# A change to a kernel

A Trainium2 kernel in raw Bass. Each change is traced through the code before it is run; then its result is given, and at the end why.

## The inputs

The reference program's inputs, by name, type and shape:

~~~text
x: float32 [6250, 256]
src: int32 [200000]
dst: int32 [200000]
L0_gnn_W_P_w: float32 [256, 128]
L0_gnn_W_P_b: float32 [128]
L0_gnn_W_pos: float32 [1, 128]
L0_gnn_q1: float32 [128, 128]
L0_gnn_k1: float32 [128, 128]
L0_gnn_v1: float32 [128, 128]
L0_gnn_ln1_s: float32 [128]
L0_gnn_ln1_b: float32 [128]
L0_gnn_q2: float32 [128, 128]
L0_gnn_k2: float32 [128, 128]
L0_gnn_v2: float32 [128, 128]
L0_gnn_ln2_s: float32 [128]
L0_gnn_ln2_b: float32 [128]
L0_gnn_inv_w: float32 [128, 256]
L0_gnn_inv_b: float32 [256]
L0_mix_w_norm1: float32 [256]
L0_mix_w_qkv: float32 [256, 768]
L0_mix_w_out: float32 [256, 256]
L0_mix_b_out: float32 [256]
L0_mix_w_norm2: float32 [256]
L0_ffn_W_gat: float32 [256, 16]
L0_ffn_att_src: float32 [4, 4]
L0_ffn_att_dst: float32 [4, 4]
L0_ffn_b_gat: float32 [16]
L0_ffn_ln_gamma: float32 [16]
L0_ffn_ln_beta: float32 [16]
L0_ffn_W1: float32 [4, 256, 512]
L0_ffn_b1: float32 [4, 512]
L0_ffn_W2: float32 [4, 512, 256]
L0_ffn_b2: float32 [4, 256]
L0_ffn_edge_index: int32 [2, 131072]
~~~

## The kernel

This version passes the check below. Parts that the changes do not touch are left out, as marked.

~~~python
from contextlib import ExitStack, contextmanager
import numpy as np
import concourse.bass as bass
from concourse import mybir
ALU = mybir.AluOpType
ACT = mybir.ActivationFunctionType
AX = mybir.AxisListType.X
AXY = mybir.AxisListType.XY
F32 = mybir.dt.float32
BF16 = mybir.dt.bfloat16
F16 = mybir.dt.float16
I32 = mybir.dt.int32
LANES = 128
PAIR = 2
NODE_TILE = 125
WIDTH = 20
BLOCK = 2 * WIDTH
BUCKETS = 50
RUN = 16
SPANS = 3
SLOTS_F = SPANS * RUN
OWN = 8192
GROUP = 4
SLOTS = 4
# ... lines 25 to 40 left out
class Graph:
    def __init__(self, nc, name, key, other, edges, parts, nodes):
# ... lines 43 to 54 left out
        self.edge_tiles = PAIR * self.pairs
        self.chunks = -(-(self.edge_tiles + SLOTS_F) // LANES)
        self.table = nc.dram_tensor(f"{name}_table", [LANES * LANES * self.chunks], F32, kind="Internal").ap()
# ... lines 58 to 66 left out
def sem_set(nc, ctx, prefix, names):
    handles = ctx.enter_context(semaphores(nc, [f"{prefix}_{n}" for n in names]))
    return dict(zip(names, handles))
def constants(nc, ctx):
    def sb(name, shape, dt=F32):
        return ctx.enter_context(nc.sbuf_tensor(name, shape, dt))
# ... lines 73 to 76 left out
    c.ident16 = sb("ident16", [LANES, LANES], BF16)
# ... lines 78 to 110 left out
def sort_constants(nc, st, pairs):
    def sb(name, shape, dt=F32):
        return st.enter_context(nc.sbuf_tensor(f"sort_{name}", shape, dt))
# ... lines 114 to 124 left out
    s.prev, s.same, s.before = (sb(n, [LANES, GROUPS]) for n in ("prev", "same", "before"))
    with semaphores(nc, ["sort_const_steps"]) as (ready,), nc.Block() as block:
        @block.gpsimd
        def _(pool):
# ... lines 129 to 150 left out
            def keep(mask, rule, pattern, base, by):
                chain(pool.affine_select(out=mask[:], in_=mask[:], compare_op=rule, fill=0.0, base=base,
                                         pattern=pattern, channel_multiplier=by))
# ... lines 154 to 161 left out
def sort_edges(nc, c, s, g):
    p, n, blocks = g.parts, g.groups, g.blocks
    rows = SPANS * LANES
    with ExitStack() as st:
        def sb(name, shape, dt=F32):
            return st.enter_context(nc.sbuf_tensor(f"{g.name}_{name}", shape, dt))
# ... lines 168 to 198 left out
        ps_a, ps_b, ps_c = psum("ps_a", 2), psum("ps_b", 2), psum("ps_c", 1)
# ... lines 200 to 235 left out
        def _(dve):
# ... lines 237 to 308 left out
            for k in range(blocks):
                last = dve.tensor_scalar(past[:, k, :], s.row_no[0:BUCKETS + 1], row0_t[:, 2 * k:2 * k + 1], None,
# ... lines 311 to 366 left out
        def _(act):
            for k in range(blocks):
# ... lines 369 to 372 left out
                act.copy(slot[:, k % 2], slot_i[:, k % 2]).then_inc(m["slot16"], 1)
        @block.tensor
        def _(pe):
# ... lines 376 to 392 left out
            pe.transpose(ps_b[0:BUCKETS, 3 * n:4 * n], tile0[:, 1:], c.ident[0:n, 0:n]).then_inc(m["turned"], 1)
# ... lines 394 to 399 left out
            for a in range(2):
                half = g.pairs // 2
# ... lines 402 to 444 left out
def unpack(nc, st, c, g):
    g.idx = st.enter_context(nc.sbuf_tensor(f"{g.name}_idx", [LANES, g.edge_tiles], I32))
    g.loc = st.enter_context(nc.sbuf_tensor(f"{g.name}_loc", [LANES, g.edge_tiles], BF16))
    per = 4
    rounds = -(-g.edge_tiles // (per * LANES))
    with ExitStack() as us:
# ... lines 451 to 456 left out
        m = sem_set(nc, us, f"{g.name}_un", ["lists_in", "turned", "steps", "taken", "row_ready", "rows_out"])
        block = us.enter_context(nc.Block())
        @block.sync
        def _(sp):
            sp.dma_start(lists[:], g.table.rearrange("(q p l) -> p q l", p=LANES, l=LANES)).then_inc(m["lists_in"], 16)
# ... lines 462 to 475 left out
        def _(dve):
# ... lines 477 to 481 left out
            for r in range(rounds):
# ... lines 483 to 489 left out
                last = dve.tensor_scalar(g.loc[:, a:b], near_r, 1.0, None, ALU.subtract)
# ... lines 491 to 497 left out
def wait(eng, sem, value):
    if not isinstance(value, int) or value > 0:
        eng.wait_ge(sem, value)
# ... lines 501 to 517 left out
def edge_steps(eng, total, parts, beside=None, last=0):
    lags = [lag for lag, _ in parts]
    for n in range(-max(lags), max(total - min(lags), last)):
        for lag, part in parts:
            k = n + lag
            if 0 <= k < total:
                part(k, k // SLOTS, k % SLOTS)
        if beside is not None:
            beside(n)
def node_steps(eng, total, parts):
    pipeline(eng, total, 2, parts)
def load_local(sp, g, local, sems, used, beside=None, last=0):
    def part(k, r, j):
        wait(sp, used, (k - SLOTS) + 1)
        sp.nop(nofuse=True)
# ... lines 533 to 537 left out
def gather_rows(pool, g, rows, source, gathered, used, also=None):
    for k in range(g.edge_tiles // GROUP):
        j = k % SLOTS
        for read in (used, also):
            if read is not None:
                wait(pool, read, (k - SLOTS) + 1)
        for e in range(GROUP):
            t = k * GROUP + e
            pool.indirect_dma_start(rows(j, e), None, source,
                                    bass.IndirectOffsetOnAxis(ap=g.idx[:, t:t + 1], axis=0))\
                .then_inc(gathered[j], 16)
# ... lines 549 to 551 left out
def attend(nc, c, name, g, qs, kv, acc, mix=None):
    with ExitStack() as st:
        def sb(n, shape, dt=F32):
            return st.enter_context(nc.sbuf_tensor(f"{name}_{n}", shape, dt))
# ... lines 556 to 567 left out
        m = sem_set(nc, st, name, ["tiles_in", "one_hots", "near_hots", "q_ready", "prods",
                                   "dots", "clips", "exps", "weighted", "summed", "added"])
        m["gathered"] = c.gathered[name]
        m["local_in"] = st.enter_context(semaphores(nc, [f"{name}_local_in{j}" for j in range(SLOTS)]))
        total = g.edge_tiles // GROUP
        side = Mix(nc, c, st=st, **mix) if mix else None
        last = side.last if side else 0
# ... lines 575 to 578 left out
        def _(sp):
            sp.dma_start(tile_of[:], g.pair_tile.rearrange("(a n) -> a n", a=1)).then_inc(m["tiles_in"], 16)
# ... lines 581 to 587 left out
        def _(pe):
            pe.wait_ge(m["tiles_in"], 16)
# ... lines 590 to 598 left out
            def add_up(k, r, j):
                pe.wait_ge(m["weighted"], k + 1)
                pe.wait_ge(m["one_hots"], k + 1)
                wait(pe, m["added"], 2 * (k - 2) + 2)
# ... lines 603 to 619 left out
        def _(dve):
            dve.wait_ge(m["tiles_in"], 16)
            def dots(k, r, j):
                dve.wait_ge(m["q_ready"], k + 1)
                dve.wait_ge(m["gathered"][j], (r + 1) * (16 * GROUP))
# ... lines 625 to 628 left out
            def one_hot(k, r, j):
                wait(dve, m["summed"], (k - SLOTS) + 1)
# ... lines 631 to 638 left out
            def sum_dots(k, r, j):
                dve.wait_ge(m["prods"], k + 1)
                wait(dve, m["clips"], k - 1)
                dve.tensor_reduce(dots_sb[:, j % 2, :], prod[:].rearrange("p (h d) -> p h d", d=HEAD),
                                  AX, ALU.add).then_inc(m["dots"], 1)
# ... lines 644 to 654 left out
            def add_sums(k, r, j):
                dve.wait_ge(m["summed"], k + 1)
                for p in range(GROUP // PAIR):
                    t = node_tile(dve, k * (GROUP // PAIR) + p)
                    a = at(acc, t)
                    wait(dve, m["added"], 2 * k + p)
                    dve.tensor_tensor(a, a, ps_sum[j % 2][0:NODE_TILE, p * 256:p * 256 + SUMS], ALU.add)\
                        .then_inc(m["added"], 1)
            edge_steps(dve, total, [(0, dots), (2, near_hot), (0, sum_dots), (-1, weigh), (0, clip), (1, one_hot),
                                    (-2, add_sums)], side and (lambda n: side.vector(dve, n)), last)
GIN = 256
# ... lines 666 to 673 left out
MIX_PACE, MIX_BATCH, MIX_RING = 8, 5, 7
class Mix:
    def __init__(self, nc, c, ins, st, X, mean, rstd, mean_rstd, mix_rstd, key_values, key_sums):
        def sb(n, shape, dt=F32):
            return st.enter_context(nc.sbuf_tensor(f"mix_{n}", shape, dt))
        def psum(n):
            return st.enter_context(nc.psum_tensor(f"mix_{n}", [LANES, 512], F32))
        self.c, self.ins, self.X, self.tiles, self.two = c, ins, X, X.shape[1], KC * NODE_TILE
# ... lines 682 to 692 left out
        self.ps_t, self.ps_q, self.ps_o, self.ps_h = (psum(n) for n in ("ps_t", "ps_q", "ps_o", "ps_h"))
        self.m = sem_set(nc, st, "mix", ["w_in", "w_ready", "normed", "turned", "turned_sb", "q_ps", "q_copied",
# ... lines 695 to 697 left out
        self.last = MIX_PACE * (self.tiles - 1) + 21 + MIX_BATCH
    def tile_at(self, n, offset):
        t, late = divmod(n - offset, MIX_PACE)
# ... lines 701 to 705 left out
        m, ins = self.m, self.ins
# ... lines 707 to 713 left out
    def vector(self, dve, n):
# ... lines 715 to 736 left out
        if t is not None:
            dve.wait_ge(m["o_ps"], t + 1)
            wait(dve, m["o_ready"], t)
            dve.tensor_scalar(self.den[:], self.ps_o[:, two:2 * two], 1e-6, None, ALU.add).then_inc(m["den"], 1)
# ... lines 741 to 745 left out
        if t is not None:
            dve.wait_ge(m["inverse"], t + 1)
            wait(dve, m["h_ps"], t)
            dve.tensor_tensor(self.o[:], self.ps_o[:, 0:two], self.den[:], ALU.mult).then_inc(m["o_ready"], 1)
        t = self.tile_at(n, 15)
        if t is not None:
# ... lines 752 to 754 left out
            dve.tensor_tensor(h, h, self.ps_h[0:NODE_TILE, 0:GIN], ALU.add).then_inc(m["h_out"], 1)
# ... lines 756 to 763 left out
        if t is not None:
            dve.wait_ge(m["squared"], t + 1)
            dve.tensor_reduce(at2(self.ms, t), self.square[:], AX, ALU.add).then_inc(m["ms"], 1)
# ... lines 767 to 826 left out
    def scalar(self, act, n):
        m = self.m
        t = self.tile_at(n, 4)
        if t is not None:
            act.wait_ge(m["turned"], t + 1)
            wait(act, m["q_ps"], t)
            act.copy(self.xT[:], self.ps_t[:, 0:self.two].rearrange("p (c n) -> p c n", c=KC))\
                .then_inc(m["turned_sb"], 1)
        t = self.tile_at(n, 6)
        if t is not None:
            act.wait_ge(m["q_ps"], t + 1)
            wait(act, m["q_ready"], t)
            act.copy(self.q_raw[:], self.ps_q[:, 0:self.two]).then_inc(m["q_copied"], 1)
        t = self.tile_at(n, 8)
        if t is not None:
            act.wait_ge(m["q_min"], t + 1)
            act.activation(self.q[:], self.q[:], ACT.Exp).then_inc(m["q_exped"], 1)
        t = self.tile_at(n, 14)
        if t is not None:
            wait(act, m["scaled"], t + 1 - MIX_RING)
            act.nop(nofuse=True)
            wait(act, m["stepped"], t + 1 - MIX_RING)
            act.nop(nofuse=True)
            act.activation(self.H[:, t % MIX_RING], self.X[:, t], ACT.Identity, scale=at2(self.rstd, t),
                           bias=at2(self.mean_rstd, t)).then_inc(m["h_base"], 1)
        b = self.batch_at(n, 18)
        if b is not None:
            a = b * MIX_BATCH
            act.wait_ge(m["ms"], a + MIX_BATCH)
            act.activation(self.ms[:, a:a + MIX_BATCH], self.ms[:, a:a + MIX_BATCH], ACT.Sqrt, scale=1.0 / GIN,
                           bias=self.c.eps6[0:NODE_TILE, :]).then_inc(m["root"], 1)
FH, EXPERTS = 4, 4
FE = FH * EXPERTS
SPLIT = 3
ROW = FE + FH + SPLIT * FH // 2
# ... lines 862 to 867 left out
def enter(nc, c, ins, X, E, qs, kv, acc, mean, rstd, mean_rstd, mix_rstd, key_values, key_sums):
# ... lines 869 to 872 left out
    with ExitStack() as st:
        def sb(n, shape, dt=F32):
            return st.enter_context(nc.sbuf_tensor(f"enter_{n}", shape, dt))
# ... lines 876 to 895 left out
        m = sem_set(nc, st, "enter", ["w_in", "w_ready", "cleared", "chain", "var_ready", "std_ready", "ms_ready",
# ... lines 897 to 912 left out
        def _(sp):
# ... lines 914 to 916 left out
            rows = kv.rearrange("(t p) d -> t p d", p=NODE_TILE)
            for t in range(tiles):
                sp.wait_ge(m["kv_copied"], t + 1)
                sp.nop(nofuse=True)
                sp.dma_start(rows[t], kv_sb[:, t % 2, :]).then_inc(stored[t % 2], 16)
# ... lines 922 to 928 left out
        def _(dve):
            chain = Chain(dve, m["chain"])
            dve.memset(v[:, :, :, LANES:LANES + 1], 1.0).then_inc(m["w_ready"], 1)
            def statistics(t):
                if t % CHUNK == 0:
                    dve.wait_ge(x_in[t // CHUNK], 16)
                last = dve.bn_stats(stats[:, t], X[:, t])
# ... lines 936 to 1053 left out
        def _(act):
# ... lines 1055 to 1068 left out
            def copy_turned(t, h):
                act.wait_ge(m["turned"], t + 1)
                wait(act, m["projected"], t - 1)
                act.copy(xT[:, h], turned_ps.rearrange("p (c n) -> p c n", c=KC)).then_inc(m["turned_sb"], 1)
            def copy_mix_kv(t, h):
# ... lines 1074 to 1078 left out
                act.activation(v[:, h, :, 0:LANES],
                               ps_kv[h][0:NODE_TILE, GIN:2 * GIN].rearrange("p (c n) -> p c n", c=KC), ACT.Identity,
                               scale=at2(ratio, t)).then_inc(m["v_copied"], 1)
            def copy_kv(t, h):
                act.wait_ge(m["qkv"], t + 1)
                act.copy(qs[:, t], ps_p[0:NODE_TILE, 0:D]).then_inc(m["q_copied"], 1)
                wait(act, stored[h], t // 2 * 16)
                act.nop(nofuse=True)
                act.copy(kv_sb[:, h, :], ps_p[0:NODE_TILE, D:3 * D]).then_inc(m["kv_copied"], 1)
# ... lines 1088 to 1110 left out
class Norm:
    def __init__(self, nc, c, name, st, acc, E, scale, shift):
        def sb(n, shape):
            return st.enter_context(nc.sbuf_tensor(f"{name}_{n}", shape, F32))
        self.c, self.acc, self.E, self.scale, self.shift = c, acc, E, scale, shift
# ... lines 1116 to 1118 left out
        self.m = sem_set(nc, st, name, ["w_in", "var_ready", "root_ready", "normed"])
# ... lines 1120 to 1122 left out
    def vector(self, dve, chain, i):
# ... lines 1124 to 1136 left out
        dve.tensor_reduce(var, self.tmp[:], AX, ALU.add).then_inc(m["var_ready"], 1)
# ... lines 1138 to 1144 left out
    def scalar(self, act, i):
        m, a = self.m, slice(i * CHUNK, (i + 1) * CHUNK)
        act.wait_ge(m["var_ready"], i + 1)
        act.activation(self.var[:, a], self.var[:, a], ACT.Sqrt, scale=1.0 / D, bias=self.c.eps6[0:NODE_TILE, :])\
            .then_inc(m["root_ready"], 1)
def between(nc, c, ins, acc, E, qs, kv):
    tiles = E.shape[1]
    chunks = tiles // CHUNK
    with ExitStack() as st:
        def sb(n, shape, dt=F32):
            return st.enter_context(nc.sbuf_tensor(f"between_{n}", shape, dt))
# ... lines 1156 to 1162 left out
        m = sem_set(nc, st, "between", ["w_in", "chain", "cleared", "turned", "turned_sb", "qkv", "q_copied",
# ... lines 1164 to 1167 left out
        def _(sp):
# ... lines 1169 to 1171 left out
            rows = kv.rearrange("(t p) d -> t p d", p=NODE_TILE)
            for t in range(tiles):
                sp.wait_ge(m["kv_copied"], t + 1)
                sp.nop(nofuse=True)
                sp.dma_start(rows[t], kv_sb[:, t % 2, :]).then_inc(stored[t % 2], 16)
# ... lines 1177 to 1208 left out
        def _(act):
            def copy_turned(t, h):
                act.wait_ge(m["turned"], t + 1)
                wait(act, m["qkv"], t - 1)
                act.copy(ET[:, h, :], ps_t[h][:, 0:NODE_TILE]).then_inc(m["turned_sb"], 1)
            def copy_qkv(t, h):
                act.wait_ge(m["qkv"], t + 1)
                act.copy(qs[:, t], ps_p[h][0:NODE_TILE, 0:D]).then_inc(m["q_copied"], 1)
                wait(act, stored[h], t // 2 * 16)
                act.nop(nofuse=True)
                act.copy(kv_sb[:, h, :], ps_p[h][0:NODE_TILE, D:3 * D]).then_inc(m["kv_copied"], 1)
# ... lines 1220 to 1229 left out
def leave(nc, c, ins, acc, E, X, mean, rstd, row, a_dst, best, table, x_rows, x_turned, layer):
    tiles = E.shape[1]
    chunks = tiles // CHUNK
    with ExitStack() as st:
        def sb(n, shape, dt=F32):
            return st.enter_context(nc.sbuf_tensor(f"leave_{n}", shape, dt))
# ... lines 1236 to 1249 left out
        m = sem_set(nc, st, "leave", ["w_in", "chain", "turned", "turned_sb", "x_ps", "added", "var_ready",
# ... lines 1251 to 1255 left out
        def _(sp):
# ... lines 1257 to 1271 left out
            sp.wait_ge(m["rows"], 1)
            sp.dma_start(table.rearrange(TILE_ROWS, p=NODE_TILE), row[:]).then_inc(m["stored"], 16)
# ... lines 1274 to 1278 left out
        def _(pe):
# ... lines 1280 to 1285 left out
            def times_inv(t, h):
                pe.wait_ge(m["turned_sb"], t + 1)
                wait(pe, m["added"], t - 1)
# ... lines 1289 to 1317 left out
        def _(act):
            def copy_turned(t, h):
                act.wait_ge(m["turned"], t + 1)
                wait(act, m["x_ps"], t - 1)
                act.copy(ET[:, h, :], ps_t[h][:, 0:NODE_TILE]).then_inc(m["turned_sb"], 1)
# ... lines 1323 to 1333 left out
            def h_out(t, h):
                act.wait_ge(m["h_ps"], t + 1)
                act.copy(row[:, t, 0:FE], ps_h[h][0:NODE_TILE, 0:FE]).then_inc(m["h_out"], 1)
# ... lines 1337 to 1354 left out
        def _(dve):
            chain = Chain(dve, m["chain"])
            normal.vector(dve, chain, 0)
            for i in range(chunks):
                a = slice(i * CHUNK, (i + 1) * CHUNK)
                for t in range(i * CHUNK, (i + 1) * CHUNK + 1):
                    if t < (i + 1) * CHUNK:
                        dve.wait_ge(m["x_ps"], t + 1)
                        dve.tensor_tensor(X[:, t], X[:, t], ps_x[t % 2][0:NODE_TILE, 0:GIN], ALU.add)\
                            .then_inc(m["added"], 1)
                    if t > i * CHUNK:
                        dve.wait_ge(m["added"], t)
                        last = dve.bn_stats(stats[:, t - 1], X[:, t - 1])
                chain(last)
# ... lines 1369 to 1373 left out
                chain(dve.tensor_scalar(var[:, a], var[:, a], 1.0 / GIN, None, ALU.mult))
# ... lines 1375 to 1379 left out
                                         op0=ALU.mult, op1=ALU.mult).then_inc(m["stats"], 1)
                if i + 1 < chunks:
                    normal.vector(dve, chain, i + 1)
            dve.wait_ge(m["h_out"], tiles)
            dve.wait_ge(m["w_in"], 80)
            for n, sums in ((0, row[:, :, FE:FE + FH]), (1, a_dst[:])):
                chain(dve.tensor_tensor(tmp[:], row[:, :, 0:FE], over(att[:, n, :], tiles), ALU.mult))
                chain(dve.tensor_reduce(sums, tmp[:].rearrange("p t (h e) -> p t h e", e=EXPERTS), AX, ALU.add))
            parts = row[:, :, FE + FH:ROW].bitcast(BF16)
            split3(dve, chain, [parts[:, :, n * FH:(n + 1) * FH] for n in range(SPLIT)], row[:, :, FE:FE + FH], rest[:])
            dve.tensor_copy(best[:], row[:, :, FE:FE + FH]).then_inc(m["rows"], 1)
def neighbour_max(nc, c, g, table, best, src_sb, layer):
    with ExitStack() as st:
        def sb(n, shape, dt=F32):
            return st.enter_context(nc.sbuf_tensor(f"max_{n}", shape, dt))
# ... lines 1395 to 1410 stand in the diff
        topped = [m["topped0"], m["topped1"], m["topped2"], m["topped3"]]
        m["gathered"] = c.gathered["max"]
        m["local_in"] = st.enter_context(semaphores(nc, [f"max_local_in{j}" for j in range(SLOTS)]))
        total = g.edge_tiles // GROUP
        layer.buffers(st)
        block = st.enter_context(nc.Block())
        @block.sync
        def _(sp):
            sp.dma_start(tile_of[:], g.pair_tile.rearrange("(a n) -> a n", a=1)).then_inc(m["tiles_in"], 16)
            layer.load_x(sp, 0)
            load_local(sp, g, local, m, m["far_ready"], lambda n: layer.sync(sp, n), layer.last)
# ... lines 1422 to 1429 stand in the diff
                pe.wait_ge(m["gathered"][j], (r + 1) * (16 * GROUP))
# ... lines 1431 to 1446 stand in the diff
        def _(act):
            def copy_a(k, r, j):
# ... lines 1449 to 1480 stand in the diff
                    t = dve.value_load(tile_of[0:1, bass.ds(k * (GROUP // PAIR) + p, 1)], min_val=0,
                                       max_val=g.tiles - 1)
                    wait(dve, m["maxed"], 2 * k + p)
                    dve.tensor_tensor(at(best, t), at(best, t), top[:, j % 2, p, :], ALU.max).then_inc(m["maxed"], 1)
            edge_steps(dve, total, [(1, far_of), (0, tops), (-1, maxes)], lambda n: layer.vector(dve, n), layer.last)
def router_weights(nc, c, row, a_dst, best, node_info, gacc):
    tiles = row.shape[1]
    with ExitStack() as st:
        def sb(n, shape):
            return st.enter_context(nc.sbuf_tensor(f"self_{n}", shape, F32))
        info = sb("info", [NODE_TILE, tiles, 2 * FH])
        rest = sb("rest", [NODE_TILE, tiles, 2 * FH])
        own = sb("own", [NODE_TILE, tiles, FH])
        m = sem_set(nc, st, "self", ["chain", "own_ready", "exp_ready"])
        block = st.enter_context(nc.Block())
        @block.vector
        def _(dve):
            chain = Chain(dve, m["chain"])
            top = info[:, :, FH:2 * FH]
            chain(dve.tensor_tensor(top, best[:], a_dst[:], ALU.add))
            chain(dve.scalar_tensor_tensor(out=top, in0=top, scalar=0.2, in1=top, op0=ALU.mult, op1=ALU.max))
            chain(dve.tensor_tensor(own[:], row[:, :, FE:FE + FH], a_dst[:], ALU.add))
            chain(dve.scalar_tensor_tensor(out=own[:], in0=own[:], scalar=0.2, in1=own[:], op0=ALU.mult, op1=ALU.max))
            dve.tensor_tensor(own[:], own[:], top, ALU.subtract).then_inc(m["own_ready"], 1)
# ... lines 1505 to 1507 left out
            for h in range(FH):
                last = dve.tensor_tensor(gacc[:, :, h * EXPERTS:(h + 1) * EXPERTS],
                                         row[:, :, h * EXPERTS:(h + 1) * EXPERTS],
                                         gacc[:, :, FE + h:FE + h + 1].broadcast_to([NODE_TILE, tiles, EXPERTS]), ALU.mult)
            chain(last)
        @block.scalar
        def _(act):
            act.wait_ge(m["own_ready"], 1)
            act.activation(gacc[:, :, FE:FE + FH], own[:], ACT.Exp).then_inc(m["exp_ready"], 1)
WIDE = 8
SPLIT_SUMS = SPLIT * (FE + FH)
def neighbour_sum(nc, c, g, src_sb, node_info, gacc, ans):
    pairs = WIDE // PAIR
    with ExitStack() as st:
        def sb(n, shape, dt=F32):
            return st.enter_context(nc.sbuf_tensor(f"gs_{n}", shape, dt))
# ... lines 1524 to 1537 left out
        m = sem_set(nc, st, "gs", ["tiles_in", "cleared", "one_hots", "near_hots", "fetched", "info", "sums", "leaky",
# ... lines 1539 to 1541 left out
        total = g.edge_tiles // WIDE
        block = st.enter_context(nc.Block())
        def steps(eng, pieces):
# ... lines 1545 to 1548 left out
        def _(sp):
            sp.dma_start(tile_of[:], g.pair_tile.rearrange("(a n) -> a n", a=1)).then_inc(m["tiles_in"], 16)
# ... lines 1551 to 1561 left out
        def _(pool):
            def weigh(k, r, j):
                pool.wait_ge(m["exps"], k + 1)
                pool.tensor_tensor(vals[:, j % 2, :, 0:FE].rearrange("p e (h x) -> p e h x", h=FH),
                                  src_of(k)[:, :, 0:FE].rearrange("p e (h x) -> p e h x", h=FH),
                                  vals[:, j % 2, :, FE:FE + FH].unsqueeze(3)
                                  .broadcast_to([LANES, WIDE, FH, EXPERTS]), ALU.mult).then_inc(m["weighted"], 1)
# ... lines 1569 to 1578 left out
        def _(pe):
            pe.wait_ge(m["tiles_in"], 16)
# ... lines 1581 to 1594 left out
            def add_up(k, r, j):
                pe.wait_ge(m["split"], k + 1)
                pe.wait_ge(m["one_hots"], k + 1)
                wait(pe, m["added"], pairs * (k - 2) + pairs)
# ... lines 1599 to 1607 left out
        def _(act):
            def exps(k, r, j):
                act.wait_ge(m["less"], k + 1)
                wait(act, m["split"], k - 1)
                act.activation(vals[:, j % 2, :, FE:FE + FH], e_sb[:, j % 2], ACT.Exp).then_inc(m["exps"], 1)
            def high(k, r, j):
                act.wait_ge(m["weighted"], k + 1)
                wait(act, m["summed"], k - 1)
                act.copy(parts[:, j % 2, :, 0, :], vals[:, j % 2]).then_inc(m["high"], 1)
            def middle(k, r, j):
                act.wait_ge(m["rest"], k + 1)
                act.copy(parts[:, j % 2, :, 1, :], rest[:, j % 2]).then_inc(m["middle"], 1)
            steps(act, [(-1, middle), (0, exps), (0, high)])
        @block.vector
        def _(dve):
# ... lines 1623 to 1625 left out
            dve.wait_ge(m["tiles_in"], 16)
            def gather_info(k, r, j):
                dve.wait_ge(m["fetched"], k + 1)
                wait(dve, m["less"], k - 1)
                dve.tensor_reduce(info[:, j % 2], ps_n[j % 2][:, 0:WIDE * SPLIT * 2 * FH]
                                  .rearrange("p (e n f) -> p e f n", e=WIDE, n=SPLIT), AX, ALU.add).then_inc(m["info"], 1)
# ... lines 1632 to 1636 left out
            def one_hot(k, r, j):
                wait(dve, m["summed"], (k - 4) + 1)
                dve.tensor_tensor(hot[:, j], node_no[:], g.loc[:, bass.ds(k * WIDE, WIDE)].unsqueeze(2)
                                  .broadcast_to([LANES, WIDE, NODE_TILE]), ALU.is_equal).then_inc(m["one_hots"], 1)
# ... lines 1641 to 1653 left out
            def add_sum(p):
                def add(k, r, j):
                    t = node_tile(dve, k * pairs + p)
                    dve.wait_ge(m["summed"], k + 1)
                    wait(dve, m["added"], pairs * k + p)
                    dve.tensor_tensor(at(acc3, t), at(acc3, t), ps_sum[j % 2][0:NODE_TILE, p * SPLIT_SUMS:
                                                                              (p + 1) * SPLIT_SUMS], ALU.add)\
                        .then_inc(m["added"], 1)
# ... lines 1662 to 1664 left out
            dve.wait_ge(m["added"], pairs * total)
            for n in range(SPLIT):
                chain(dve.tensor_tensor(gacc[:], gacc[:], acc3[:, :, n * (FE + FH):(n + 1) * (FE + FH)], ALU.add))
def gates(nc, c, ins, gacc, gate, ans):
    tiles = gacc.shape[1]
    with ExitStack() as st:
        def sb(n, shape):
            return st.enter_context(nc.sbuf_tensor(f"gate_{n}", shape, F32))
# ... lines 1673 to 1679 left out
        m = sem_set(nc, st, "gate", ["w_in", "chain", "var_ready", "root_ready", "exp_in", "exp_ready"])
# ... lines 1681 to 1695 left out
        def _(dve):
# ... lines 1697 to 1700 left out
            for h in range(FH):
                last = dve.tensor_tensor(agg[:, :, h * EXPERTS:(h + 1) * EXPERTS],
# ... lines 1703 to 1711 left out
            dve.tensor_reduce(var[:], sq[:], AX, ALU.add).then_inc(m["var_ready"], 1)
# ... lines 1713 to 1730 left out
            dve.tensor_tensor(score[:], score[:], each(mean[:], EXPERTS), ALU.subtract).then_inc(m["exp_in"], 1)
# ... lines 1732 to 1735 left out
            chain(dve.tensor_tensor(gate[:], score[:], each(mean[:], EXPERTS), ALU.mult))
# ... lines 1737 to 1739 left out
PARTS = 2 * EXPERTS
FIRST = 8
class Experts:
    def __init__(self, nc, c, ins, tiles, x_turned, outs, st):
        def sb(n, shape):
            return st.enter_context(nc.sbuf_tensor(f"ex_{n}", shape, F32, side="right"))
        self.nc, self.c, self.ins, self.x_turned, self.outs = nc, c, ins, x_turned, outs
        self.steps = tiles // 2
        self.units = self.steps * PARTS
        self.w1 = sb("w1", [LANES, EXPERTS, KC, HIDDEN])
        self.w2 = sb("w2", [LANES, EXPERTS, HC, GIN])
        self.b1 = sb("b1", [LANES, EXPERTS, HC])
        self.b2 = sb("b2", [NODE_TILE, EXPERTS, GIN])
        self.m = sem_set(nc, st, "ex", ["w_in", "hidden", "gelus", "summed", "added"])
        self.loads = 16 * (2 + 2 * EXPERTS)
        self.last = FIRST + (self.units + 16) * 4 // 3 + 2
    def load_weights(self, sp):
        m, ins = self.m, self.ins
        sp.dma_start(self.w1[:], ins["L0_ffn_W1"].rearrange("e (c p) n -> p e c n", p=LANES)).then_inc(m["w_in"], 16)
        sp.dma_start(self.w2[:], ins["L0_ffn_W2"].rearrange("e (c p) n -> p e c n", p=LANES)).then_inc(m["w_in"], 16)
        for e in range(EXPERTS):
            sp.dma_start(self.b1[:, e, :], ins["L0_ffn_b1"][e].rearrange("(c p) -> p c", p=LANES),
                         allow_slow_non_contiguous=True).then_inc(m["w_in"], 16)
            load_row(sp, self.b2[:, e, :], ins["L0_ffn_b2"][e], m["w_in"])
    def buffers(self, st):
        def sb(n, shape):
# ... lines 1766 to 1772 stand in the diff
        self.saved = st.enter_context(semaphores(self.nc, [f"ex_saved{j}" for j in range(2)]))
    def unit(self, n):
        u = (n - FIRST) * 3 // 4
        return u if n == FIRST or n > FIRST and u != (n - 1 - FIRST) * 3 // 4 else None
    def load_x(self, sp, s):
        wait(sp, self.m["hidden"], PARTS * (s - 1))
        sp.dma_start(self.xT[:, s % 2].rearrange("p t c n -> p t (c n)"),
                     self.x_turned[2 * s:2 * s + 2].rearrange("t p f -> p t f")).then_inc(self.x_in[s % 2], 16)
    def sync(self, sp, n):
        u = self.unit(n)
        if u is None:
            return
# ... lines 1785 to 1798 stand in the diff
            return
        if u == 0:
            pe.wait_ge(m["w_in"], self.loads)
        v = u - 3
        if 0 <= v < self.units:
            e, k = v % PARTS // 2, v % 2
            pe.wait_ge(m["gelus"], v // 2 * 2 + 2)
            wait(pe, m["added"], v)
            for hc in range(HC):
                ins = pe.matmul(self.ps_o[0:NODE_TILE, 0:GIN], self.hid[:, e % 2, hc, k * NODE_TILE:(k + 1) * NODE_TILE],
                                self.w2[:, e, hc, :], start=hc == 0, stop=hc == HC - 1)
            ins.then_inc(m["summed"], 1)
        if u < self.units:
            s, e, k = u // PARTS, u % PARTS // 2, u % 2
            if u % PARTS == 0:
# ... lines 1814 to 1822 left out
    def scalar(self, act, n):
        m, u = self.m, self.unit(n)
        if u is None or u >= self.units:
            return
        if u == 0:
            act.wait_ge(m["w_in"], self.loads)
        e, k = u % PARTS // 2, u % 2
        act.wait_ge(m["hidden"], u + 1)
        wait(act, m["summed"], u // 2 * 2 - 2)
        for i in range(2):
            ins = act.activation(self.hid[:, e % 2, 2 * k + i, :], self.ps_h[:, i * TWO:(i + 1) * TWO], ACT.Gelu,
                                 bias=self.b1[:, e, 2 * k + i:2 * k + i + 1])
        ins.then_inc(m["gelus"], 1)
    def vector(self, dve, n):
        m, u = self.m, self.unit(n)
        if u is None or not 0 <= u - 3 < self.units:
            return
        v = u - 3
# ... lines 1841 to 1852 stand in the diff
        self.nc, self.x_rows, self.outs, self.pairs = nc, x_rows, outs, tiles // 2
        self.early = st.enter_context(nc.sbuf_tensor("ans_early", [NODE_TILE, EARLY, 2, ALL], F32, side="right"))
        self.loaded = st.enter_context(semaphores(nc, [f"ans_loaded{j}" for j in range(HELD)]))
    def more(self, st):
        self.late = st.enter_context(self.nc.sbuf_tensor("ans_late", [NODE_TILE, HELD - EARLY, 2, ALL], F32))
    def slot(self, p):
        j = p % HELD
        return self.early[:, j] if j < EARLY else self.late[:, j - EARLY]
    def load(self, q, p):
        to, done = self.slot(p), self.loaded[p % HELD]
        q.dma_start(to[:, :, 0:EXPERTS * GIN], self.outs[2 * p:2 * p + 2].rearrange("t p f -> p t f")).then_inc(done, 16)
        q.dma_start(to[:, :, EXPERTS * GIN:ALL], self.x_rows.rearrange(TILE_ROWS, p=NODE_TILE)[:, 2 * p:2 * p + 2])\
            .then_inc(done, 16)
def answer(nc, ans, gate, out):
    with ExitStack() as st:
        stored = st.enter_context(semaphores(nc, [f"ans_stored{j}" for j in range(HELD)]))
        m = sem_set(nc, st, "ans", ["added"])
# ... lines 1870 to 1872 left out
        def _(sp):
            for p in range(HELD, pairs):
                sp.wait_ge(stored[p % HELD], 16)
                ans.load(sp, p)
        @block.scalar
        def _(act):
            for p in range(pairs):
                act.wait_ge(m["added"], PARTS * (p + 1))
                act.dma_start(out.rearrange(TILE_ROWS, p=NODE_TILE)[:, 2 * p:2 * p + 2],
                              ans.slot(p)[:, :, EXPERTS * GIN:ALL]).then_inc(stored[p % HELD], 16)
            for j in range(HELD):
                act.wait_ge(stored[j], 16 * len(range(j, pairs, HELD)))
        @block.vector
        def _(dve):
            for p in range(pairs):
                dve.wait_ge(ans.loaded[p % HELD], 32 * (p // HELD + 1))
                for e in range(EXPERTS):
                    for n in range(2):
                        x = ans.slot(p)[:, n, EXPERTS * GIN:ALL]
                        if e:
                            dve.wait_ge(m["added"], PARTS * p + 2 * e + n - 1)
                        dve.scalar_tensor_tensor(out=x, in0=ans.slot(p)[:, n, e * GIN:(e + 1) * GIN],
                                                 scalar=at(gate, 2 * p + n)[:, e:e + 1], in1=x, op0=ALU.mult,
                                                 op1=ALU.add).then_inc(m["added"], 1)
def program(nc, ins, out):
    with ExitStack() as ctx:
        moved = {n: ctx.enter_context(nc.semaphore(f"{n}_moved")) for n in ("gnn", "gat")}
        gathered = {n: [ctx.enter_context(nc.semaphore(f"{n}_gathered{j}")) for j in range(SLOTS)]
                    for n in ("att1", "att2", "max")}
        c = constants(nc, ctx)
        c.moved, c.gathered = moved, gathered
        gnn = Graph(nc, "gnn", ins["src"], ins["dst"], 200000, NODE_TILE, 6250)
        ei = ins["L0_ffn_edge_index"]
        gat = Graph(nc, "gat", ei[1], ei[0], 131072, NODE_TILE, 6250)
        tiles = gnn.tiles
        kv = nc.dram_tensor("kv", [gnn.nodes, 2 * D], F32, kind="Internal").ap()
        x_rows = nc.dram_tensor("x_rows", [gnn.nodes, GIN], F32, kind="Internal").ap()
        x_turned = nc.dram_tensor("x_turned", [tiles, LANES, KC * NODE_TILE], F32, kind="Internal").ap()
        outs = nc.dram_tensor("outs", [tiles, NODE_TILE, EXPERTS * GIN], F32, kind="Internal").ap()
        rows = nc.dram_tensor("rows", [gnn.nodes, ROW], F32, kind="Internal").ap()
        place(nc, c, (gnn, gat))
        def sb(stack, name, shape, dt=F32):
            return stack.enter_context(nc.sbuf_tensor(name, shape, dt))
        mean, rstd = (sb(ctx, n, [NODE_TILE, tiles]) for n in ("mean", "rstd"))
        routed = ctx.enter_context(ExitStack())
        weights, x_stack = ExitStack(), ExitStack()
        X = sb(x_stack, "X", [NODE_TILE, tiles, GIN])
        with ExitStack() as gs:
# ... lines 1921 to 1933 left out
                attend(nc, c, "att2", gnn, qs, kv, acc)
            row, a_dst, best = (routed.enter_context(nc.sbuf_tensor(n, [NODE_TILE, tiles, width], F32, side="right"))
                                for n, width in (("row", ROW), ("a_dst", FH), ("best", FH)))
            layer = Experts(nc, c, ins, tiles, x_turned, outs, weights)
            leave(nc, c, ins, acc, E, X, mean, rstd, row, a_dst, best, rows, x_rows, x_turned, layer)
        x_stack.close()
        gate = sb(ctx, "gate", [NODE_TILE, tiles, EXPERTS])
        with ExitStack() as gs:
# ... lines 1942 to 1948 stand in the diff
                router_weights(nc, c, row, a_dst, best, node_info, gacc)
                ans = Answer(nc, ctx, x_rows, outs, tiles)
                neighbour_sum(nc, c, gat, src_sb, node_info, gacc, ans)
            ans.more(gs)
            gates(nc, c, ins, gacc, gate, ans)
            answer(nc, ans, gate, out)
def kernel(**inputs):
    import concourse.bacc as bacc
    from concourse.bass_utils import run_bass_kernel_spmd as run
    nc = bacc.Bacc("TRN2", target_bir_lowering=False, num_devices=1)
    arrays, ins = {}, {}
# ... lines 1960 to 1962 left out
        ins[name] = nc.dram_tensor(f"in_{name}", a.shape, mybir.dt.from_np(a.dtype), kind="ExternalInput").ap()
# ... lines 1964 to 1967 left out
~~~

## The check

Each version is built for the chip and then run in the instruction-level simulator with its race detector on. The run must end, and the outputs must be finite and agree with the reference within bounds. A version can fail by a data race, a semaphore race, a deadlock, NaN or inf, wrong values, a read of memory that it has not written, or a refusal by the build. The simulator fills memory that was never written with NaN and refuses most reads of bytes that still belong to an earlier tile. The race detector takes semaphore waits and drains, with what follows from them, as order. Queue order serves between TensorE's matmuls and transposes, except in the row-tile case below; on another engine it does not order a compute instruction's write after an earlier compute instruction's read, whatever the distance. It also counts as data races, when nothing orders them, two engines on one PSUM bank and 32-partition quadrant, reads included; two matmuls from different row tiles of one tiling mode into one bank and quadrant; and two Pool instructions in which different Q7 cores both read or both write the same 16 partitions, the cores being counted from each operand's start partition. A wait on an engine's compute instruction covers its earlier compute instructions. Most reads of SBUF or PSUM bytes last written under another tensor's name are refused, padding included.

## Change 1, to the kernel above

~~~diff
--- before.py
+++ after.py
@@ -1395,16 +1395,14 @@
         def psum(n, count, dt=F32):
             return [st.enter_context(nc.psum_tensor(f"max_{n}{h}", [LANES, 2048 // (4 if dt == F32 else 2)], dt))
                     for h in range(count)]
-        rows = sb("rows", [LANES, SLOTS, GROUP, ROW])
         local = sb("local", [NODE_TILE, SLOTS, GROUP * LANES], BF16)
         far = sb("far", [NODE_TILE, 2, GROUP * LANES], BF16)
         a_t = sb("a_t", [SPLIT * FH, 2, GROUP * LANES], BF16)
-        junk = sb("junk", [NODE_TILE, 2, 8, PAIR * LANES], BF16)
         top = sb("top", [NODE_TILE, 2, GROUP // PAIR, FH])
         tile_of = sb("tile_of", [1, g.pairs], I32)
         ps_a = psum("ps_a", 2, BF16)
         ps_b = psum("ps_b", 4)
-        m = sem_set(nc, st, "max", ["tiles_in", "far_ready", "a_turned", "a_sb", "kept",
+        m = sem_set(nc, st, "max", ["tiles_in", "far_ready", "a_turned", "a_sb",
                                     "tops", "maxed"] + [f"spread{n}" for n in range(4)] +
                     [f"topped{n}" for n in range(4)])
         spread = [m["spread0"], m["spread1"], m["spread2"], m["spread3"]]
@@ -1422,8 +1420,10 @@
             layer.saved_all(sp)
         @block.gpsimd
         def _(pool):
-            gather_rows(pool, g, lambda j, e: rows[:, j, e, :], table, m["gathered"], used=m["a_turned"],
-                        also=m["kept"])
+            for t in range(g.edge_tiles):
+                pool.indirect_dma_start(src_sb[:, t, :], None, table,
+                                        bass.IndirectOffsetOnAxis(ap=g.idx[:, t:t + 1], axis=0))\
+                    .then_inc(m["gathered"][t // GROUP % SLOTS], 16)
         @block.tensor
         def _(pe):
             def turn_a(k, r, j):
@@ -1431,16 +1431,22 @@
                 wait(pe, m["a_sb"], k - 1)
                 for e in range(GROUP):
                     ins = pe.transpose(ps_a[j % 2][0:SPLIT * FH, e * LANES:(e + 1) * LANES],
-                                       rows[:, j, e, FE + FH:ROW].bitcast(BF16), c.ident16[:])
+                                       src_sb[:, k * GROUP + e, FE + FH:ROW].bitcast(BF16), c.ident16[:])
                 ins.then_inc(m["a_turned"], 1)
             def spread_a(k, r, j):
                 pe.wait_ge(m["a_sb"], k + 1)
+                pe.wait_ge(m["far_ready"], k + 1)
                 for n in range(4):
+                    own = slice(n // 2 * 256, (n // 2 + 1) * 256)
                     wait(pe, topped[n], k)
+                    pe.matmul(ps_b[n][0:NODE_TILE, :].rearrange("p (i e) -> p i e", i=2),
+                              c.ident16[0:NODE_TILE, 0:NODE_TILE],
+                              far[:, j % 2, own].unsqueeze(1).broadcast_to([NODE_TILE, 2, PAIR * LANES]),
+                              start=True, stop=False)
                     for i in range(2):
                         head = n % 2 * 2 + i
                         ins = pe.matmul(ps_b[n][0:NODE_TILE, i * 256:(i + 1) * 256], c.pick_head[:, head, :],
-                                        a_t[:, j % 2, n // 2 * 256:(n // 2 + 1) * 256], start=True, stop=True)
+                                        a_t[:, j % 2, own], start=False, stop=i == 1)
                     ins.then_inc(spread[n], 1)
             edge_steps(pe, total, [(0, spread_a), (1, turn_a)], lambda n: layer.tensor(pe, n), layer.last)
         @block.scalar
@@ -1449,32 +1455,22 @@
                 act.wait_ge(m["a_turned"], k + 1)
                 wait(act, m["spread3"], k - 1)
                 act.copy(a_t[:, j % 2, :], ps_a[j % 2][0:SPLIT * FH, 0:GROUP * LANES]).then_inc(m["a_sb"], 1)
-            def keep(k, r, j):
-                act.wait_ge(m["gathered"][j], (r + 1) * (16 * GROUP))
-                act.nop(nofuse=True)
-                act.copy(src_sb[:, bass.ds(k * GROUP, GROUP), :], rows[:, j, :, 0:FE + FH]).then_inc(m["kept"], 1)
-            edge_steps(act, total, [(1, copy_a), (0, keep)], lambda n: layer.scalar(act, n), layer.last)
+            edge_steps(act, total, [(1, copy_a)], lambda n: layer.scalar(act, n), layer.last)
         @block.vector
         def _(dve):
             dve.wait_ge(m["tiles_in"], 16)
             def far_of(k, r, j):
                 dve.wait_ge(m["local_in"][j], (r + 1) * 16)
-                wait(dve, m["topped3"], k - 1)
+                wait(dve, m["spread3"], k - 1)
                 dve.tensor_scalar(far[:, j % 2, :], local[:, j], c.lane_no[0:NODE_TILE, :], -1e30, ALU.not_equal,
                                   ALU.mult).then_inc(m["far_ready"], 1)
             def tops(k, r, j):
-                dve.wait_ge(m["far_ready"], k + 1)
                 wait(dve, m["maxed"], 2 * (k - 2) + 2)
                 for n in range(4):
                     dve.wait_ge(spread[n], k + 1)
-                    dve.nop(nofuse=True)
-                    for i in range(2):
-                        head = n % 2 * 2 + i
-                        ins = dve.tensor_tensor_reduce(
-                            out=junk[:, j % 2, 2 * n + i, :], in0=far[:, j % 2, n // 2 * 256:(n // 2 + 1) * 256],
-                            in1=ps_b[n][0:NODE_TILE, i * 256:(i + 1) * 256], scale=1.0, scalar=-1e30,
-                            op0=ALU.add, op1=ALU.max, accum_out=top[:, j % 2, n // 2, head:head + 1])
-                    ins.then_inc(topped[n], 1)
+                    dve.tensor_reduce(top[:, j % 2, n // 2, n % 2 * 2:n % 2 * 2 + 2],
+                                      ps_b[n][0:NODE_TILE, :].rearrange("p (i e) -> p i e", i=2), AX, ALU.max)\
+                        .then_inc(topped[n], 1)
             def maxes(k, r, j):
                 dve.wait_ge(m["topped3"], k + 1)
                 for p in range(GROUP // PAIR):
@@ -1766,7 +1762,7 @@
             return st.enter_context(self.nc.sbuf_tensor(f"ex_{n}", shape, F32))
         self.xT = sb("xT", [LANES, 2, 2, KC, NODE_TILE])
         self.hid = sb("hid", [LANES, 2, HC, TWO])
-        self.y = sb("y", [NODE_TILE, 2, 2, EXPERTS, GIN])
+        self.y = sb("y", [NODE_TILE, 2, 2, 2, GIN])
         self.ps_h, self.ps_o = (st.enter_context(self.nc.psum_tensor(f"ex_{n}", [LANES, 512], F32))
                                 for n in ("ps_h", "ps_o"))
         self.x_in = st.enter_context(semaphores(self.nc, [f"ex_x_in{j}" for j in range(2)]))
@@ -1785,14 +1781,15 @@
         s, late = divmod(u - 4, PARTS)
         if late == 0 and 0 < s + 1 < self.steps:
             self.load_x(sp, s + 1)
-        s, late = divmod(u - 15, PARTS)
-        if late == 0 and 0 <= s < self.steps:
-            sp.wait_ge(self.m["added"], PARTS * (s + 1))
-            sp.dma_start(self.outs[2 * s:2 * s + 2].rearrange("t p f -> p t f"),
-                         self.y[:, s % 2].rearrange("p t e d -> p t (e d)")).then_inc(self.saved[s % 2], 16)
+        half, late = divmod(u - 10, PARTS // 2)
+        if late == 0 and 0 <= half < 2 * self.steps:
+            s, e = half // 2, half % 2 * 2
+            sp.wait_ge(self.m["added"], PARTS // 2 * (half + 1))
+            sp.dma_start(self.outs[2 * s:2 * s + 2, :, e * GIN:(e + 2) * GIN].rearrange("t p f -> p t f"),
+                         self.y[:, half % 2].rearrange("p t e d -> p t (e d)")).then_inc(self.saved[half % 2], 16)
     def saved_all(self, sp):
         for j in range(2):
-            sp.wait_ge(self.saved[j], 16 * len(range(j, self.steps, 2)))
+            sp.wait_ge(self.saved[j], 16 * self.steps)
     def tensor(self, pe, n):
         m, u = self.m, self.unit(n)
         if u is None:
@@ -1841,12 +1838,13 @@
         s, e, k = v // PARTS, v % PARTS // 2, v % 2
         if v == 0:
             dve.wait_ge(m["w_in"], self.loads)
-        if v % PARTS == 0:
-            wait(dve, self.saved[s % 2], 16 * (s // 2))
+        half = v // (PARTS // 2)
+        if v % (PARTS // 2) == 0:
+            wait(dve, self.saved[half % 2], 16 * (half // 2))
         dve.wait_ge(m["summed"], v + 1)
-        dve.tensor_tensor(self.y[:, s % 2, k, e, :], self.ps_o[0:NODE_TILE, 0:GIN], self.b2[:, e, :], ALU.add)\
+        dve.tensor_tensor(self.y[:, half % 2, k, e % 2, :], self.ps_o[0:NODE_TILE, 0:GIN], self.b2[:, e, :], ALU.add)\
             .then_inc(m["added"], 1)
-EARLY, HELD = 4, 16
+EARLY, HELD = 2, 16
 ALL = (EXPERTS + 1) * GIN
 class Answer:
     def __init__(self, nc, st, x_rows, outs, tiles):
@@ -1942,7 +1940,7 @@
             gacc = sb(gs, "gacc", [NODE_TILE, tiles, FE + FH])
             node_info = sb(gs, "node_info", [NODE_TILE, tiles, SPLIT, 2 * FH], BF16)
             with ExitStack() as edges:
-                src_sb = sb(edges, "src_sb", [LANES, gat.edge_tiles, FE + FH])
+                src_sb = sb(edges, "src_sb", [LANES, gat.edge_tiles, ROW])
                 unpack(nc, edges, c, gat)
                 neighbour_max(nc, c, gat, rows, best, src_sb, layer)
                 weights.close()
~~~

### Trace

1. Inventory, in diff order.
 - Buffers: `rows` and `junk` go, and so does semaphore `kept`. `src_sb` takes the gathers.
 - Pool: `gather_rows(..., used=m["a_turned"], also=m["kept"])` becomes a bare loop over `g.edge_tiles`, incrementing `gathered[t // GROUP % SLOTS]`.
 - PE: `turn_a` reads `src_sb`. `spread_a` adds a wait on `far_ready` and an identity matmul over a whole `ps_b[n]` bank, and the head matmuls now accumulate.
 - ACT: `keep` goes.
 - DVE: `far_of` waits on `spread3`, and `tops` is one `tensor_reduce` per bank.
 - Experts: `y` is halved, and its stores and `saved` counts go by half step.
 - `EARLY` goes from 4 to 2, and `src_sb` widens from 20 to `ROW` words.

2. Shapes. `ROW` = 16 + 4 + 3*4//2 = 26. `src_sb[:, t, :]` is 26 words, a table row. The slice `FE + FH:ROW` is words 20 to 25, which is 12 bf16, so the transpose output `[0:SPLIT * FH, ...]` has 12 partitions. The shapes agree.
 Padding reads are covered too, since each `src_sb` row is written whole by its own DMA. The printed later reader, `weigh`, takes `0:FE`. The body of `src_of` is left out.

3. Space. `src_sb` grows 24 bytes per edge tile. At least 131072/128 = 1024 tiles gives 24576 bytes or more.
 Against that, `rows` frees 1664, `junk` 8192, `y` 8192, and `ans_early` 20480 in its own phase. `ans_late` takes those 20480 back after `edges` has closed. Some of the other residents are left out, so no total can be formed and no refusal can be shown.

4. Accumulation in `ps_b[n]`. The identity matmul has stationary `[125,125]` and moving `[125,2,256]`, for 512 fp32 columns, exactly one bank, with `start=True`. Then i=0 writes columns 0..255 and i=1 writes 256..511, both `start=False`.
 Does the second head clear the first? No: only the first matmul clears bits. By the Trainium skill's PSUM page, later matmuls add where the bit is set, and the first matmul set all 512 columns.
 The K=125 and K=12 operands both start at partition 0, so they are not different row tiles. PE order serves between them.

5. Values. Each element of `far` is 0 or bf16(-1e30). The identity has a single 1 per row, so the products are finite. Where `far` is 0, the sum is the three bf16 parts as before. Elsewhere it stays near -1e30, which `ALU.max` against `best` discards. No inf and no wrong maximum.

6. Reuse of `far`. For k=2, `far_of` overwrites slot 0 after `spread3 >= 1`, which is group 0's last matmul. Matmuls complete in program order, so all four reads of slot 0 are over. PE in turn waits `far_ready >= k + 1`.
 Deadlock? At DVE step n, `far_of(n+1)` needs `spread3 >= n`, which `tops(n-1)` already waited for. PE `spread_a(n)` needs `far_of(n)`, issued at DVE step n-1, and `topped[n]` from the previous group. No cycle.

7. `tops`. `tensor_reduce` reads `[125,2,256]` from one PSUM bank and writes `[125,2]` in SBUF, which is legal for DVE. It waits `spread[n] >= k + 1`, and the next overwrite waits `topped[n]`, so PE and DVE are kept apart on the bank. `top` is reused after `maxed >= 2*(k-2)+2`, and `maxes` waits `topped3`, whose instruction comes after the other three on DVE.

8. Experts. With 25 steps there are 50 halves. Half h uses units v=4h..4h+3 and slot h%2.
 - h=0: the store is issued at u=10 after `added >= 4`.
 - h=2: DVE writes at v=8 (u=11) after `saved[0] >= 16`. That store belongs to u=10, one unit earlier on SP.
 - h=49: the store comes at u=206, and the schedule reaches about u=216.
 Each `saved` semaphore gets 25 stores, matching `16 * self.steps`. The columns `e*GIN:(e+2)*GIN` with e=0 or 2 match `e % 2` in `y`. Only one store per `saved` semaphore is in flight, since the next one needs `added` increments that follow the DVE wait.

9. The `EARLY` change. `slot(p)` sends j<2 to `early` and the rest to `late[:, j-2]`, whose size is 14. It is consistent in printed lines. The loads themselves are left out.

10. Gathers. The removed call carried `wait(pool, read, (k - SLOTS) + 1)` for both `a_turned` and `kept`. Those waits protected slots of `rows`, and `src_sb` has no slots, so the data hazard they guarded is gone. Did they serve anything else?
 Before: group 4's four DMAs on `gathered[0]` were issued only after `a_turned >= 1`, which followed PE's `gathered[0] >= 64`. While PE waited for 64, only group 0's 4*16 = 64 increments could exist.
 Now: Pool issues tiles 0..3 on `gathered[0]`, 4..7 on [1], 8..11 on [2], 12..15 on [3], and then tiles 16..19 on `gathered[0]` again with no wait. Tiles 32..35 follow the same way.

11. PE's wait for k=0 is `pe.wait_ge(m["gathered"][j], (r + 1) * (16 * GROUP))`, that is `gathered[0] >= 64`. Does queue order save it? The DMA page of the Trainium skill says each of 16 engines posts its own +1, that they finish independently, and that two in-flight DMAs on one semaphore can let an early completion of the later one fill the count.
 Example: 15 engines have finished tiles 0..3, giving 60, and four of them have finished tile 16, giving 64. The sixteenth engine has not landed any of group 0. PE then passes and transposes stale `src_sb` bytes.
 The same holds in the middle: for k=100 the wait is `gathered[0] >= 26*64`, and groups 104, 108 and later can contribute. Only the last wait on each semaphore, equal to its whole count, is exact.

12. Does any other edge order group 4 after PE's wait? The Pool block holds only the gather loop, with no wait on PE. `gathered` is not cleared between groups, and the index APs `g.idx[:, t:t+1]` are ready beforehand. Nothing closes it. At block end the final waits do cover all gathers for `neighbour_sum`.

13. Ranking. The met fault is that `gathered[j] >= 64*(r+1)` can be satisfied by increments of different groups. It exists from the first reuse of the semaphore, at tile 16. The stale read by `turn_a` is its consequence, so a data race report is the second candidate. Space is undecided, and the remaining changes close. The forecast is a semaphore race. Its chief doubt is whether the detector takes DMAs of one Pool queue as completing in order.

Verdict before the run: it fails with a semaphore race (chance of passing: 22 in 100).

### Result

The version failed with a semaphore race.

~~~text
SemaphoreRace: PE (I-116330) waits for semaphore $110 max_gathered0 >= 64, which can be met by Pool (I-112945) (incremented it to 16), Pool (I-112948) (incremented it to 32), Pool (I-112951) (incremented it to 48), Pool (I-112954) (incremented it to 64) and also by Pool (I-112951) (incremented it to 48), Pool (I-112954) (incremented it to 64), Pool (I-112993) (incremented it to 80), Pool (I-112996) (incremented it to 96): on hardware the wait may pass after either.
~~~

## Trying a fix

Step 11 found this fault. PE's `max_gathered0 >= 64` should count tiles 0 to 3 (16 to 64), but tiles 16 and 17 (80 and 96) can fill it. Pool's bare loop needs the dropped `a_turned` wait before each group; `kept` guarded only the removed copy.

~~~diff
--- before.py
+++ after.py
@@ -1422,4 +1422,6 @@
         def _(pool):
             for t in range(g.edge_tiles):
+                if t % GROUP == 0:
+                    wait(pool, m["a_turned"], t // GROUP - SLOTS + 1)
                 pool.indirect_dma_start(src_sb[:, t, :], None, table,
                                         bass.IndirectOffsetOnAxis(ap=g.idx[:, t:t + 1], axis=0))\
~~~

Group k's gathers now follow `a_turned >= k - 3`, an increment behind PE's wait for group k - 4 on the same semaphore, so no later group can fill that count. PE needs only earlier gathers to get there, so no cycle arises, and no space is added. The remaining risk is a fault hidden behind the first, in the accumulation with K=125 and K=12, the halved `y` or left-out users of `src_sb` and `EARLY`. Chance of passing: 85 in 100.

The patched version passed the check.

The run confirms that the restored `a_turned` wait cures the semaphore race, with no deadlock or second fault behind it; the patched version was not run on a chip. It gives up gathers running freely ahead: group k waits until group k - 4 is turned, though `src_sb` has no slots to protect. More semaphores would allow a longer lead. The other hunks passed together, so none is proven alone.

## Why change 1 failed

The rule comes from the Trainium skill's DMA page: the engines of a DMA post their +1 independently, so when two DMAs in flight share a semaphore, the later one can fill the earlier one's count.

Before the change, `wait(pool, read, (k - SLOTS) + 1)` in `gather_rows` protected these lines. It served the slots of `rows` and also held back the next use of each semaphore.

By the same page a chip would be harmed, since `turn_a` could transpose words that had not landed (not run).

The trace in hindsight. The forecast before the run was right, and steps 10 and 11 decided it. The recount holds: 15*4 + 4 = 64 in step 11, 26*64 for k=100, and in step 8 the last half stored at u=206 with 25 stores per `saved` semaphore.

The result settles the doubt in step 13 for this wait: the checker does not take the increments of these DMAs of one Pool queue as landing in order. The pass of the patched version, which keeps the wider `src_sb`, settles the space total left open in step 3. Step 12's claim that the index APs are ready beforehand rests partly on left-out lines of `unpack`.

To carry over. When a DMA destination stops being a ring and its slot waits are removed, check whether those waits also kept two unfinished groups off one completion semaphore. If they did, the increments of each reuse must be ordered after the consumer's wait for the earlier group, or after the increments which that wait counts.
